# A change to a kernel

A Trainium2 kernel in Tile for eight cores. Each change is traced through the code before it is run; then its result is given, and at the end why.

## The inputs

From the reference program:

~~~python
kernel_name = 'mk_adaln_d1_jaxref_r4_645181'
~~~

The reference program's inputs, by name, type and shape, before any split over the cores:

~~~text
L0_attn_x: bfloat16 [16, 512, 256]
L0_attn_W_in: bfloat16 [512, 256]
L0_attn_W_state: bfloat16 [128, 256]
L0_attn_W_dt: bfloat16 [128, 256]
L0_attn_b_dt: bfloat16 [128]
L0_attn_A_log: bfloat16 [128]
L0_attn_W_C: bfloat16 [256, 128]
L0_attn_D: bfloat16 [256]
L0_attn_W_out: bfloat16 [256, 256]
L0_ffn_W_r: bfloat16 [256, 256]
L0_ffn_W_k: bfloat16 [256, 256]
L0_ffn_W_v: bfloat16 [256, 256]
L0_ffn_mu_r: bfloat16 [256]
L0_ffn_mu_k: bfloat16 [256]
L0_c: bfloat16 [16, 256]
L0_wmod: bfloat16 [256, 1536]
~~~

## The kernel

This version passes the check below. Parts that the changes do not touch are left out, as marked.

~~~python
import math
from concourse import bass, mybir
from concourse.libnrt import PhysicalAddress, get_dma_mask_from_physical, logical_to_physical_core_id
from concourse.masks import make_identity
BF = mybir.dt.bfloat16
F32 = mybir.dt.float32
ACT = mybir.ActivationFunctionType
ALU = mybir.AluOpType
ENG = mybir.EngineType
E10M1 = math.exp(10.0) - 1.0
CHUNKS = [(b, t, 1) for b in range(2) for t in range(0, 512, 128)]
NCH = len(CHUNKS)
# ... lines 13 to 35 stand in the diff
    return {"L0_attn_x": (ax, None, None), "L0_c": (ax, None)}
class Bank:
    def __init__(self, plan, cls):
        self.cls, self.t = cls, None
        plan.banks.append(self)
    def f(self, n=512):
        return self.t[:, 0:n]
# ... lines 43 to 49 stand in the diff
    def op(self, eng, r=(), w=(), bank=(), prio=0.0, at=0.0, after=()):
        o = Op(eng, prio, at, bank, r, w)
        for k in list(r) + list(w):
            if k in self.writer:
                o.preds.add(self.writer[k])
        for k in w:
            o.preds.update(self.readers.get(k, ()))
        o.preds.update(after)
        for k in r:
            self.readers.setdefault(k, []).append(o)
        for k in w:
            self.writer[k] = o
            self.readers[k] = []
        o.preds.discard(o)
        self.ops.append(o)
        return o
    def run(self, banks, fill):
# ... lines 67 to 72 stand in the diff
                    fill()
                continue
# ... lines 75 to 81 stand in the diff
def act(n, psum=True, ptr=0):
    return n / 1.2 + (51.0 if psum else 93.0) + 93.0 * ptr
def pe(n, m=1):
    return m * max(n * 0.52, 27.0)
def kernel(tc, ins, outs):
    nc = tc.nc
    V, S, G, T = nc.vector, nc.scalar, nc.gpsimd, nc.tensor
    x = ins["L0_attn_x"]
    out = outs[0]
    P = Plan()
    op = P.op
    with (
        tc.sbuf_pool(name="w", bufs=1) as wp,
        tc.psum_pool(name="ps", bufs=1) as pp,
        tc.manual_schedule(),
    ):
        def wt(name, shape, dt=BF):
            return wp.tile(shape, dt, name=name)
        banks = {c: [pp.tile([128, 1024] if c == "pt" else [128, 512], BF if c == "pt" else F32, name=f"{c}{i}") for i in range(n)] for c, n in PSUM_BANKS.items()}
        xq = [wt(f"x{q}", [128, 2, 256]) for q in range(4)]
# ... lines 102 to 113 left out
        def load_x(q):
            v = x[q // 2, 256 * (q % 2):256 * (q % 2) + 256, :]
            nc.sync.dma_start(out=xq[q][:], in_=v.rearrange("(j p) d -> p j d", j=2))
        def load_mod(a, b):
            nc.sync.dma_start(out=wmod[:, :, a * 256:b * 256], in_=rows("L0_wmod")[:, :, a * 256:b * 256])
        for ko, e in enumerate((S, nc.sync)):
            e.dma_start(out=cT[:, ko, :], in_=ins["L0_c"][:, ko * 128:(ko + 1) * 128].rearrange("b p -> p b"))
        S.preload_act_table_set("silu_and_others")
        load_x(0)
        load_x(1)
        load_mod(0, 2)
        nc.sync.dma_start(out=w_sd[:, 0, :], in_=ins["L0_attn_W_state"][:, :])
        nc.sync.dma_start(out=w_sd[:, 1, :], in_=ins["L0_attn_W_dt"][:, :])
        nc.sync.dma_start(out=w_in[:, 0:2], in_=rows("L0_attn_W_in")[:, 0:2])
        load_x(2)
        load_x(3)
        nc.sync.dma_start(out=w_in[:, 2:4], in_=rows("L0_attn_W_in")[:, 2:4])
        nc.sync.dma_start(out=w_o[:], in_=rows("L0_attn_W_out"))
        load_mod(2, 6)
        nc.sync.dma_start(out=w_c[:], in_=rows("L0_attn_W_C"))
        nc.sync.dma_start(out=w_k[:], in_=rows("L0_ffn_W_k"))
        nc.sync.dma_start(out=w_r[:], in_=rows("L0_ffn_W_r"))
        nc.sync.dma_start(out=w_v[:], in_=rows("L0_ffn_W_v"))
        AT = dict(x0=3200., c=2750., x1=3930., mod0=4430., ws=4750., wd=4950., wu=5450., x2=5900., x3=6350., wg=6750., wo=7130., mod1=8720., wc=9080., wk=9450., wr=9850., wv=10250., alog=4450., dmu=5950.)
        ident = wt("ident", [128, 128])
# ... lines 139 to 144 stand in the diff
        for b in range(2):
            G.memset(h2T[b][:, :, 0:2], 0.0)
        for i, n in enumerate(["L0_attn_b_dt", "L0_attn_A_log"]):
            G.dma_start(out=small[:, i:i + 1], in_=ins[n][:].rearrange("(p o) -> p o", o=1))
        for i, n in enumerate(["L0_attn_D", "L0_ffn_mu_r", "L0_ffn_mu_k"]):
            G.dma_start(out=small[:, 2 + 2 * i:4 + 2 * i], in_=ins[n][:].rearrange("(k p) -> p k", p=128))
        scal = wt("scal", [128, 8], F32)
        omu = wt("omu", [128, 4], F32)
        b_dt = scal[:, 0:1]
        def fill():
            t = banks["po"][PSUM_BANKS["po"] - 1]
            T.matmul(t[:, 0:128], ident[:], ident[:], start=True, stop=True)
        th_c = wt("th_c", [128, 4], F32)
        cTf = cT[:].rearrange("p k b -> p (k b)")
        sc = wt("sc", [128, 2, 3, 2])
        tv = th_c[:].rearrange("p (k b) -> p k b", k=2)
        o_tanh = op({"act": (97., lambda: S.activation(out=th_c[:], in_=cTf, func=ACT.Tanh, scale=0.5))}, w=["thc"], at=AT["c"])
        op({"dve": (73., lambda: V.scalar_tensor_tensor(out=th_c[:], in0=th_c[:], scalar=1.0, in1=cTf, op0=ALU.add, op1=ALU.mult))}, r=["thc"], w=["thc"])
        for i in range(3):
            op({"dve": (71., lambda i=i: V.tensor_copy(sc[:, :, i, :], tv))}, r=["thc"], w=[f"sc{i}"])
            if i < 2:
                op({"dve": (73., lambda i=i: V.tensor_tensor(out=tv, in0=tv, in1=sc[:, :, i, :], op=ALU.subtract))}, r=[f"sc{i}"], w=["thc"])
        SC = ["sc0", "sc1", "sc2"]
        def mod_cols(m0, m1, name, at, plus):
            n = 2 * (m1 - m0)
            ps = Bank(P, "pm")
            t3 = wt(name + "3", [128, n, 3, 2], F32)
            r = wt(name, [128, n, 2], F32)
            def mm():
                for s in range(n):
                    for ko in range(2):
                        c0 = m0 * 256 + s * 128
                        T.matmul(ps.t[:, 6 * s:6 * s + 6], wmod[:, ko, c0:c0 + 128], sc[:, ko].rearrange("p i b -> p (i b)"), start=ko == 0, stop=ko == 1)
            op({"pe": (pe(6, 2 * n), mm)}, r=SC, w=[name + "p"], bank=[ps], at=at)
            op({"dve": (dve(6 * n), lambda: V.tensor_scalar(out=t3[:].rearrange("p s i b -> p (s i b)"), in0=ps.f(6 * n), scalar1=0.5, scalar2=None, op0=ALU.mult)),
                "act": (act(6 * n), lambda: S.mul(t3[:].rearrange("p s i b -> p (s i b)"), ps.f(6 * n), 0.5))}, r=[name + "p"], w=[name + "3"], bank=[ps])
            def add(e, a, b, o):
                return lambda: e.tensor_tensor(out=o, in0=a, in1=b, op=ALU.add)
            op({"dve": (80., add(V, t3[:, :, 2, :], t3[:, :, 1, :], r[:]))}, r=[name + "3"], w=[name])
# ... lines 184 to 202 stand in the diff
            xh = wt(name + "xh", [128, n, 256])
            for j in range(n):
                op({"dve": (335., lambda j=j: V.bn_stats(out=st[:, j, :], in_=src[:, j, :]))}, r=[key], w=[f"{name}s{j}"], prio=prio, at=at)
            for j in range(n):
                op({"dve": (75., lambda j=j: V.bn_aggr(out=mv[:, j, :], in_=st[:, j, :]))}, r=[f"{name}s{j}"], w=[f"{name}m{j}"], prio=prio)
            ms = [f"{name}m{j}" for j in range(n)]
# ... lines 209 to 215 stand in the diff
                    V.tensor_scalar(out=xh[:, j, :], in0=src[:, j, :], scalar1=mv[:, j, 0:1], scalar2=rs[:, j:j + 1], op0=ALU.subtract, op1=ALU.mult)
                def fg(j=j):
                    G.tensor_scalar(out=nm[:, j:j + 1], in0=mv[:, j, 0:1], scalar1=rs[:, j:j + 1], scalar2=-1.0, op0=ALU.mult, op1=ALU.mult)
                    G.tensor_scalar(out=xh[:, j, :], in0=src[:, j, :], scalar1=rs[:, j:j + 1], scalar2=nm[:, j:j + 1], op0=ALU.mult, op1=ALU.add)
                op({"dve": (256. if bf else 323., fv), "pool": (815., fg)}, r=[key, name + "r"] + ms, w=[f"{name}x{j}"], prio=prio)
            return xh
        def transposes(xh, n, name, prio):
            ps = Bank(P, "pt")
            for j in range(n):
                def f(j=j):
                    for h in range(2):
                        T.transpose(ps.t[:, h * 128 * n + j * 128:h * 128 * n + (j + 1) * 128], xh[:, j, h * 128:(h + 1) * 128], ident[:])
                op({"pe": (pe(128, 2), f)}, r=[f"{name}x{j}"], w=[f"{name}T{j}"], bank=[ps], prio=prio)
            return ps
        def affine(o, i, n, s, b):
            return {"act": (act(n, True, 2), lambda: S.activation(out=o, in_=i(), func=ACT.Identity, scale=s, bias=b)),
                    "dve": (dve(n, 2, 2), lambda: V.tensor_scalar(out=o, in0=i(), scalar1=s, scalar2=b, op0=ALU.mult, op1=ALU.add))}
        def copyout(o, i, n, bf=False):
            return {"act": (act(n), lambda: S.copy(o, i())), "dve": (dve(n, 2 if bf else 1), lambda: V.tensor_copy(o, i()))}
        def scaleout(o, i, n, s, bf=False, ptr=1):
            return {"act": (act(n, True, ptr), lambda: S.mul(o, i(), s)), "dve": (dve(n, 2 if bf else 1, ptr), lambda: V.tensor_scalar(out=o, in0=i(), scalar1=s, scalar2=None, op0=ALU.mult))}
        def wtrans(src, name, at, k0=0):
            p = Bank(P, "pt")
            def f():
                for ci in range(2):
                    for r in range(2):
# ... lines 242 to 247 stand in the diff
        sg = [wt(f"sg{b}", [128, 2, 512]) for b in range(2)]
        wgT = wt("wgT", [128, 2, 256])
        wsT = wt("wsT", [128, 2, 256])
        wbd = wt("wbd", [128, 2, 256])
        wgp = wtrans(w_in, "wgp", AT["wg"], 2)
        op(copyout(wgT[:].rearrange("p a b -> p (a b)"), lambda: wgp.f(), 512, True), r=["wgp"], w=["wgT"], bank=[wgp])
        wsp = Bank(P, "pt")
        for k in range(2):
            def f(k=k):
                for eo in range(2):
                    T.transpose(wsp.t[:, eo * 256 + k * 128:eo * 256 + (k + 1) * 128], w_sd[:, k, eo * 128:(eo + 1) * 128], ident[:])
            op({"pe": (pe(128, 2), f)}, w=[f"wsp{k}"], bank=[wsp], at=AT["wd" if k else "ws"])
        op(copyout(wsT[:].rearrange("p a b -> p (a b)"), lambda: wsp.f(), 512, True), r=["wsp0", "wsp1"], w=["wsT"], bank=[wsp])
        wbp = Bank(P, "pm")
        for do in range(2):
            def f(do=do):
                for eo in range(2):
                    T.matmul(wbp.t[:, do * 256:(do + 1) * 256], w_in[:, eo, do * 128:(do + 1) * 128], wsT[:, eo, :], start=eo == 0, stop=eo == 1)
            op({"pe": (pe(256, 2), f)}, r=["wsT"], w=[f"wbp{do}"], bank=[wbp], at=AT["wu"])
# ... lines 267 to 273 stand in the diff
                   r=["moda", f"a{q}T0", f"a{q}T1"], w=[f"hT{q}{h}"], bank=[ps])
        def HT(b, t0, n):
            return [f"hT{2 * b + q}{h}" for q in range(t0 // 256, (t0 + n + 255) // 256) for h in range(2)]
        def silu_gate(q, after):
            b, t0 = q // 2, 256 * (q % 2)
            pg = Bank(P, "pm")
            def f():
                for h in range(2):
                    for do in range(2):
# ... lines 283 to 292 stand in the diff
        L.append(op({"act": (95., lambda: S.activation(out=sp[:, 2:3], in_=sp[:, 1:2], func=ACT.Exp))}, r=["sp1"], w=["sp2"], after=[o_set6]))
        L.append(op({"act": (95., lambda: S.activation(out=sp[:, 3:4], in_=sp[:, 2:3], func=ACT.Ln, bias=1.0))}, r=["sp2"], w=["sp3"], after=[o_set6]))
        op({"dve": (130., lambda: V.tensor_scalar(out=nrate[:], in0=sp[:, 0:1], scalar1=sp[:, 3:4], scalar2=-1.0, op0=ALU.add, op1=ALU.mult))}, r=["sp0", "sp3"], w=["nrate"])
# ... lines 296 to 301 stand in the diff
                pd = pb = Bank(P, "pm")
                off = n
            i = f"{b}{t0}"
            def f(b=b, t0=t0, n=n, pd=pd):
                for do in range(2):
                    T.matmul(pd.f(n), wbd[:, do, 128:256], hT[b][:, do, t0:t0 + n], start=do == 0, stop=do == 1)
            op({"pe": (pe(n, 2), f)}, r=["wbd0", "wbd1"] + HT(b, t0, n), w=["pd" + i], bank=[pd])
            def f(b=b, t0=t0, n=n, pb=pb, off=off):
                for do in range(2):
# ... lines 311 to 335 stand in the diff
            for r in range(2):
                T.transpose(wcp.t[:, r * 128:(r + 1) * 128], w_c[:, r, :], ident[:])
# ... lines 338 to 376 stand in the diff
            b, t0, n = CHUNKS[k]
            ov = out[b::2, t0:t0 + n * 128, :].rearrange("r (j p) d -> j p r d", p=128)
            for arm in tc.SwitchCoreId([ENG.Pool, ENG.SP], n=512):
                rank = arm.logical % 8
                base = arm.logical - rank
                node = arm.node_id_4
                ph = [logical_to_physical_core_id(base + r, node, trn_type="TRN2") for r in range(8)]
                tgt = PhysicalAddress.from_phys(ph[0], node_id=node)
                mask = [get_dma_mask_from_physical(ph[r], ph[0]) if r else 0 for r in range(8)]
                if rank == 0:
                    cc.wait_entry_barrier(synchronizes=[gath[k][:]])
                    cc.wait_inc(cc.sems[k], sum(bin(m).count("1") for m in mask), acquire=[gath[k][:]])
                    for j in range(n):
                        nc.sync.dma_start(out=ov[j, :, 0], in_=mine[k][:, j])
                        nc.sync.dma_start(out=ov[j, :, 1:8], in_=gath[k][:, 1:8, j])
                else:
                    cc.remote_dma(gath[k][:, rank], mine[k][:], remote_sem=cc.sems[k], pid=tgt.pnc, routing_id=tgt.rid, dma_engine_mask=mask[rank])
        last_send = None
        for k, (b, t0, n) in enumerate(CHUNKS):
            N = n * 128
            pr_ = 6000.0 * (NCH - 1 - k)
            xv = xq[2 * b + t0 // 256][:, (t0 // 128) % 2:(t0 // 128) % 2 + n]
            po, py, pk, pr, pv = Bank(P, "po"), Bank(P, "pm"), Bank(P, "pm"), Bank(P, "pm"), Bank(P, "pm")
            zT = wt(f"zT{k}", [128, 2, N])
            x1 = wt(f"x1{k}", [128, n, 256])
            kr = wt(f"kr{k}", [128, 2, N])
# ... lines 403 to 425 stand in the diff
            for h in range(2):
                op(affine(H[:, h, 2 + t0:2 + t0 + N], lambda ps=ps, h=h, N=N: ps.t[:, h * N:(h + 1) * N], N, modb[:, 4 + h, b:b + 1], modb[:, 2 + h, b:b + 1]),
                   r=["modb"] + [f"b{k}T{j}" for j in range(n)], w=[f"H{k}{h}"], bank=[ps], prio=pr_)
            hk = [f"H{kk}{h}" for kk in ((k, k - 1) if t0 else (k,)) for h in range(2)]
            for h in range(2):
                def f(h=h, t0=t0, N=N, pk=pk, H=H):
                    A, B = ab["k"]
                    o = pk.t[:, h * N:(h + 1) * N]
                    for ci in range(2):
# ... lines 435 to 444 stand in the diff
                    o = pr.t[:, j * 256:(j + 1) * 256]
                    s0 = t0 + j * 128
                    for ci in range(2):
                        T.matmul(o, H[:, ci, 2 + s0:2 + s0 + 128], A[:, ci, :], start=ci == 0, stop=False)
                        T.matmul(o, H[:, ci, 1 + s0:1 + s0 + 128], B[:, ci, :], start=False, stop=ci == 1)
                op({"pe": (pe(256, 4), f)}, r=hk + ["Ar0", "Ar1", "Br0", "Br1"], w=[f"r{k}{j}"], bank=[pr], prio=pr_)
            op({"act": (act(n * 256), lambda n=n, pr=pr, th=th: S.activation(out=th[:], in_=pr.f(n * 256), func=ACT.Tanh, scale=0.5))}, r=[f"r{k}{j}" for j in range(n)], w=[f"th{k}"], bank=[pr], prio=pr_, after=[o_set18])
            def f(k=k, b=b, n=n, pv=pv, ka=ka):
                for j in range(n):
                    for ci in range(2):
                        T.matmul(pv.t[:, j * 256:(j + 1) * 256], ka[:, ci, j * 128:(j + 1) * 128], wvg[:, ci, b, :], start=ci == 0, stop=ci == 1)
            op({"pe": (pe(256, 2 * n), f)}, r=[f"ka{k}", "wvg0", "wvg1"], w=[f"v{k}"], bank=[pv], prio=pr_)
            op({"dve": (dve(256 * n), lambda n=n, rv=rv, th=th, pv=pv: V.scalar_tensor_tensor(out=rv[:], in0=th[:], scalar=1.0, in1=pv.f(n * 256), op0=ALU.add, op1=ALU.mult))}, r=[f"th{k}", f"v{k}"], w=[f"rv{k}"], bank=[pv], prio=pr_)
            def fin(e, k=k, rv=rv, x1=x1):
                return lambda: e.tensor_tensor(out=mine[k][:].rearrange("p j e -> p (j e)"), in0=rv[:], in1=x1[:].rearrange("p j e -> p (j e)"), op=ALU.add)
            op({"dve": (dve(256 * n, 2), fin(V)), "pool": (1217. if n == 2 else 679., fin(G))}, r=[f"rv{k}", f"x1{k}"], w=[f"mine{k}"], prio=pr_)
            last_send = op({"pool": (600., lambda k=k: send(k))}, r=[f"mine{k}"], w=[f"sent{k}"], prio=pr_, after=[last_send] if last_send else [])
        with tc.collective(replica_groups=[list(range(8))], shared_outs=[g[:] for g in gath], sems=NCH) as cc:
            P.run(banks, fill)
~~~

## The check

Each version is built for the chip and then run in the instruction-level simulator with its race detector on. The run must end, and the outputs must be finite and agree with the reference within bounds. A version can fail by a data race, a semaphore race, a deadlock, NaN or inf, wrong values, a read of memory that it has not written, or a refusal by the build. The simulator fills memory that was never written with NaN and refuses most reads of bytes that still belong to an earlier tile. Tile gives a tile its slot at its first write; tiles of one tag take their slots in the order in which the code first writes them, while other ready work may be reordered; a deadlock over slots is found when the kernel is built.

## Change 1, to the kernel above

~~~diff
--- before.py
+++ after.py
@@ -13,23 +13,27 @@
 SEGS = [(0, 0, 256), (0, 256, 256), (1, 0, 512)]
 ENGS = ("pe", "dve", "act", "pool")
 ORDER = [
-    2, 5, 262, 9, 85, 89, 13, 93, 97, 103, 17, 129, 21, 137, 25, -37, 28, 265, 133, 34, 273, 269, 56, 278, 60, 109, 37, 107, 141, -4, 116, 41, 177, 173,
-    185, 147, 45, 181, 221, 66, 217, -5, 76, 82, 112, 126, 122, -7, 68, 153, 229, 191, 225, 48, 149, 235, 239, 193, 74, -5, 160, -1, 156, 197, 54, 169,
-    165, 288, 298, 428, 434, 204, 200, 241, 437, 320, 421, 282, 441, 285, 214, 445, 451, 455, 459, 301, 248, 330, 209, 306, 310, -3, 244, 257, -7, 480,
-    333, 292, 463, 338, 486, 503, 499, 253, 324, -2, 352, 489, 342, 362, 465, 313, 493, 548, 508, 522, 425, 504, 528, 317, 365, 345, 388, 471, 513, 356,
-    475, 479, 370, 374, 526, -2, 688, 517, 386, -4, 412, 600, 604, 377, 394, 349, 396, 583, 402, 381, 692, 868, 609, 612, 697, 538, 571, 780, 873, 546,
-    700, 542, 579, 617, 621, 705, 575, 584, 404, 534, 864, 562, 876, 418, 625, 785, 709, 776, 788, 956, 881, 1044, 631, 713, 719, 410, 723, 633, 554, 594,
-    558, 588, 961, 952, 793, 636, 646, 1049, 797, 1220, 1132, 964, 969, 801, 642, 1040, 1225, 566, 1052, 652, 598, 648, 658, 885, 1057, 724, 730, 1216,
-    1228, 889, 661, 664, 734, 973, 670, 807, 809, 977, 1061, 672, 895, 677, 740, 812, 822, 736, 983, 752, 746, 818, 683, 897, 1137, 1128, 900, 749, 758,
-    1065, 985, 1140, 760, 828, 906, 687, 1233, 824, 988, 840, 910, 1145, 765, 834, 1149, 994, 916, 769, 998, 912, 837, 1153, 846, 922, 1237, 1071, 1073,
-    775, 848, 853, 857, 1000, 1004, 928, 1010, 1076, 925, 936, 1241, 934, 1016, 1159, 1013, 863, 1161, 1164, 1086, 1247, 1024, 1082, 1022, 941, 945, 1092,
-    1088, 1104, 1169, 1029, 1033, 1174, 1098, 1249, 1110, 1101, 1180, 1176, 1112, 1252, 1186, 1117, 1258, 1262, 1192, 1198, 1189, 1121, 1200, 1264, 951,
-    1039, 1268, 1274, 1127, 1205, 1280, 1286, 1209, 1277, 1288, 1293, 1297, 1215, 1303,
+    2, 30, 5, 9, -35, 60, 93, 64, 89, 13, 141, 17, 281, 101, 97, 648, 106, 110, 285, 21, 25, 137, 113, 289, 145, 70, 149, 154, 740, 32, 38, 158, 185, 189,
+    41, 193, 233, -2, 120, 80, 72, 86, 45, 237, -4, 52, 78, 119, 124, 58, 294, 49, 197, 202, 241, 245, 206, 133, 250, 254, 167, -10, 172, 163, -3, 168,
+    298, 182, 129, -3, 304, 314, 444, 209, 216, 257, 437, 261, 215, 220, 177, 450, 551, 317, 537, 453, 547, 543, 301, 457, -2, 264, 268, 273, 336, 563,
+    230, 226, 559, 277, 461, 481, 308, 1108, -96, 592, 465, 565, 441, 322, 469, 475, 346, 349, 487, 597, 611, 326, 329, 368, 378, 489, 381, 354, 358, 386,
+    390, 402, 372, 568, 496, 502, 573, 333, 340, 361, 495, 615, 479, 623, 631, 627, 505, 412, 404, 365, 513, 410, 517, 511, -31, 524, 393, 553, 397, 607,
+    652, 657, 579, 619, 418, 520, 530, 534, 744, 420, 749, 836, 661, 632, 841, 591, 928, 1020, 664, 1112, 933, 426, 1025, 670, 673, 845, 677, 755, 756,
+    762, 765, 1117, 642, 769, 601, 587, 636, 646, 924, 1029, 939, 832, 848, 854, 428, 434, 683, 685, 940, 946, 1204, 1016, 688, 698, 694, 1032, 1038, 857,
+    1121, 1124, 775, 777, 780, 790, 786, 1296, 861, 583, 704, 700, 710, 714, 1292, 716, 722, 949, 1129, 953, 1041, 1209, 867, 1200, 869, 1133, 959, 961,
+    1045, 796, 792, 801, 872, 878, 724, 1137, 729, 964, 1301, 1215, 1216, 1221, 1225, 1051, 882, 735, 739, 974, 806, 970, 808, 814, 884, 888, 893, 1143,
+    816, 897, 821, 1053, 825, 831, 900, 906, 1305, 908, 913, 1229, 976, 1056, 1066, 980, 985, 989, 1062, 1145, 992, 1308, 998, 917, 1072, 1148, 1313,
+    1317, 1235, 1158, 923, 1239, 1000, 1005, 1154, 1068, 1321, 1009, 1015, 1084, 1090, 1077, 1160, 1164, 1169, 1327, 1240, 1250, 1246, 1175, 1083, 1092,
+    1176, 1097, 1101, 1329, 1184, 1182, 1256, 1252, 1332, 1342, 1338, 1189, 1193, 1268, 1261, 1266, 1276, 1274, 1281, 1285, 1107, 1199, 1344, 1348, 1360,
+    1353, 1358, 1366, 1368, 1373, 1377, 1291, 1383,
 ]
 BANK_OF = [
-    0, 0, 0, 1, 1, 1, 0, 1, 2, 0, 1, 0, 1, 0, 0, 2, 3, 0, 2, 3, 0, 1, 1, 0, 1, 3, 3, 1, 0, 0, 0, 1, 3, 1, 0, 0, 0, 3, 3, 2, 0, 1, 1, 0, 1, 2, 1, 0, 1, 2,
-    3, 0, 3, 1, 0, 3, 2, 1, 3, 0, 0, 2, 0, 2, 1, 1, 1, 1, 0, 3, 2, 0,
+    0, 0, 0, 1, 1, 0, 1, 0, 2, 0, 1, 3, 2, 1, 2, 2, 3, 1, 1, 0, 0, 1, 1, 0, 0, 0, 1, 2, 1, 1, 1, 3, 0, 2, 1, 0, 1, 1, 0, 3, 2, 1, 0, 0, 0, 1, 2, 0, 1, 3,
+    3, 0, 2, 1, 0, 1, 1, 0, 3, 0, 1, 0, 1, 2, 0, 1, 0, 3, 3, 1, 2, 0,
 ]
+DFOLD = True
+SPLIT = False
+RSA = (0, 1, 2, 3)
 PSUM_BANKS = {"pt": 2, "po": 2, "pm": 4}
 def input_shard_spec():
     ax = ("core_a", "core_b", "hbm")
@@ -43,7 +47,9 @@
 class Op:
     def __init__(self, eng, prio, at, banks, r, w):
         self.eng, self.prio, self.at, self.banks, self.r, self.w = eng, prio, at, banks, r, w
-        self.preds = set()
+        self.preds, self.skip = set(), None
+    def skipped(self):
+        return self.skip is not None and self.skip[0].on == self.skip[1]
 class Plan:
     def __init__(self):
         self.ops, self.banks, self.writer, self.readers = [], [], {}, {}
@@ -67,6 +73,9 @@
         for b, i in zip(self.banks, BANK_OF):
             b.t = banks[b.cls][i]
         done = set()
+        on = {v // 4: ENGS[v % 4] for v in ORDER if v >= 0}
+        for i, o in enumerate(self.ops):
+            o.on = on[i]
         for v in ORDER:
             if v < 0:
                 for _ in range(-v):
@@ -75,7 +84,8 @@
             o = self.ops[v // 4]
             assert all(p in done for p in o.preds)
             done.add(o)
-            o.eng[ENGS[v % 4]][1]()
+            if not o.skipped():
+                o.eng[o.on][1]()
         assert len(done) == len(self.ops)
 def dve(n, mode=1, ptr=0):
     return 62.0 + n / 0.96 / mode + 59.0 * ptr
@@ -139,6 +149,8 @@
         make_identity(nc, ident[:])
         mhalf = wt("mhalf", [128, 4], F32)
         G.memset(mhalf[:], -0.5)
+        eps = wt("eps", [128, 1], F32)
+        G.memset(eps[:], 1e-5)
         zero = wt("zero", [128, 1], F32)
         G.memset(zero[:], 0.0)
         h2T = [wt(f"h2T{b}", [128, 2, 514]) for b in range(2)]
@@ -184,19 +196,19 @@
             op({"dve": (80., add(V, r[:], t3[:, :, 0, :], r[:]))}, r=[name, name + "3"], w=[name])
             op({"dve": (71., lambda: V.tensor_scalar(out=r[:, plus:plus + 2, :], in0=r[:, plus:plus + 2, :], scalar1=1.0, scalar2=None, op0=ALU.add))}, r=[name], w=[name])
             return r
-        def gate(v, key, name):
+        def gate(v, key, name, f):
             a = wt(name, [128, 2, 2], F32)
             t = wt(name + "t", [128, 2, 2], F32)
             op({"pool": (185., lambda: G.tensor_scalar(out=t[:], in0=v, scalar1=0.0, scalar2=0.5, op0=ALU.is_ge, op1=ALU.subtract)),
                 "dve": (72., lambda: V.tensor_scalar(out=t[:], in0=v, scalar1=0.0, scalar2=0.5, op0=ALU.is_ge, op1=ALU.subtract))}, r=[key], w=[name + "t"])
             op({"pool": (150., lambda: G.tensor_tensor(out=a[:], in0=t[:], in1=v, op=ALU.mult)),
                 "dve": (72., lambda: V.tensor_tensor(out=a[:], in0=t[:], in1=v, op=ALU.mult))}, r=[key, name + "t"], w=[name])
-            op({"pool": (185., lambda: G.tensor_scalar(out=a[:], in0=a[:], scalar1=0.125, scalar2=4.0, op0=ALU.max, op1=ALU.mult)),
-                "dve": (72., lambda: V.tensor_scalar(out=a[:], in0=a[:], scalar1=0.125, scalar2=4.0, op0=ALU.max, op1=ALU.mult))}, r=[name], w=[name])
+            op({"pool": (185., lambda: G.tensor_scalar(out=a[:], in0=a[:], scalar1=0.125, scalar2=4.0 * f, op0=ALU.max, op1=ALU.mult)),
+                "dve": (72., lambda: V.tensor_scalar(out=a[:], in0=a[:], scalar1=0.125, scalar2=4.0 * f, op0=ALU.max, op1=ALU.mult))}, r=[name], w=[name])
             op({"pool": (150., lambda: G.tensor_tensor(out=a[:], in0=t[:], in1=a[:], op=ALU.mult)),
                 "dve": (72., lambda: V.tensor_tensor(out=a[:], in0=t[:], in1=a[:], op=ALU.mult))}, r=[name, name + "t"], w=[name])
             return a
-        def norm(src, key, n, name, prio, at=0.0, bf=False):
+        def norm(src, key, n, name, prio, at=0.0, bf=False, after=None):
             st = wt(name + "st", [128, n, 6], F32)
             mv = wt(name + "mv", [128, n, 2], F32)
             rs = wt(name + "rs", [128, n], F32)
@@ -209,7 +221,11 @@
             def pw():
                 G.tensor_scalar(out=rs[:], in0=mv[:, :, 1], scalar1=1e-5, scalar2=None, op0=ALU.add)
                 G.tensor_tensor(out=rs[:], in0=rs[:], in1=mhalf[:, 0:n], op=ALU.pow)
-            op({"pool": (280. + 345. + 160. * n, pw)}, r=ms, w=[name + "r"], prio=prio)
+            if after:
+                op({"act": (95., lambda: S.activation(out=rs[:], in_=mv[:, :, 1], func=ACT.Ln, bias=eps[:]))}, r=ms, w=[name + "r"], prio=prio, after=after)
+                o_rs.append(op({"act": (95., lambda: S.activation(out=rs[:], in_=rs[:], func=ACT.Exp, scale=-0.5))}, r=[name + "r"], w=[name + "r"], prio=prio, after=after))
+            else:
+                op({"pool": (280. + 345. + 160. * n, pw)}, r=ms, w=[name + "r"], prio=prio)
             nm = wt(name + "nm", [128, n], F32)
             for j in range(n):
                 def fv(j=j):
@@ -242,6 +258,8 @@
                         T.transpose(p.t[:, ci * 256 + r * 128:ci * 256 + (r + 1) * 128], src[:, k0 + r, ci * 128:(ci + 1) * 128], ident[:])
             op({"pe": (pe(128, 4), f)}, w=[name], bank=[p], at=at)
             return p
+        o_set6 = op({"act": (1283., lambda: S.preload_act_table_set("natural_log_exp_and_others"))}, after=[o_tanh])
+        o_rs = []
         moda = mod_cols(0, 2, "moda", AT["mod0"], 2)
         hT = [wt(f"hT{b}", [128, 2, 512]) for b in range(2)]
         hs = [wt(f"hs{b}", [128, 512]) for b in range(2)]
@@ -267,7 +285,7 @@
             op(copyout(wbd[:, do, :], lambda do=do: wbp.t[:, do * 256:(do + 1) * 256], 256), r=[f"wbp{do}"], w=[f"wbd{do}"], bank=[wbp])
         for q in range(4):
             b, t0 = q // 2, 256 * (q % 2)
-            xh = norm(xq[q], f"x{q}", 2, f"a{q}", 0.0, AT[f"x{q}"], True)
+            xh = norm(xq[q], f"x{q}", 2, f"a{q}", 0.0, AT[f"x{q}"], True, [o_set6] if q in RSA else None)
             ps = transposes(xh, 2, f"a{q}", 0.0)
             for h in range(2):
                 op(affine(hT[b][:, h, t0:t0 + 256], lambda ps=ps, h=h: ps.t[:, h * 256:(h + 1) * 256], 256, moda[:, 2 + h, b:b + 1], moda[:, h, b:b + 1]),
@@ -283,10 +301,10 @@
                         T.matmul(pg.t[:, h * 256:(h + 1) * 256], wgT[:, do, h * 128:(h + 1) * 128], hT[b][:, do, t0:t0 + 256], start=do == 0, stop=do == 1)
             op({"pe": (pe(256, 4), f)}, r=HT(b, t0, 256) + ["wgT"], w=[f"g{q}"], bank=[pg])
             return op({"act": (act(512), lambda: S.activation(out=sg[b][:, :, t0:t0 + 256], in_=pg.f().rearrange("p (h t) -> p h t", h=2), func=ACT.Silu))}, r=[f"g{q}"], w=[f"sg{q}"], bank=[pg], after=after)
-        o_set6 = op({"act": (1283., lambda: S.preload_act_table_set("natural_log_exp_and_others"))}, after=[o_tanh])
         sp = wt("sp", [128, 4], F32)
         nrate = wt("nrate", [128, 1], F32)
-        L = []
+        L = o_rs[:]
+        o_set = {0: o_set6}
         op({"dve": (70., lambda: V.tensor_copy(scal[:, 0:2], small[:, 0:2]))}, w=["scal"], at=AT["alog"])
         op({"dve": (72., lambda: V.scalar_tensor_tensor(out=sp[:, 1:2], in0=scal[:, 1:2], scalar=-1.0, in1=scal[:, 1:2], op0=ALU.mult, op1=ALU.min))}, r=["scal"], w=["sp1"])
         op({"dve": (72., lambda: V.tensor_scalar(out=sp[:, 0:1], in0=scal[:, 1:2], scalar1=0.0, scalar2=1e-4, op0=ALU.max, op1=ALU.add))}, r=["scal"], w=["sp0"])
@@ -296,6 +314,14 @@
         dec = [wt(f"dec{b}", [128, 512], F32) for b in range(2)]
         ccs = [wt(f"cc{b}", [128, 512], F32) for b in range(2)]
         for b, t0, n in SEGS:
+            if b == 1 and 1 not in o_set and not SPLIT:
+                o_set[1] = o_set6
+                o_silu = []
+            if b == 1 and 1 not in o_set:
+                o_set18 = op({"act": (1283., lambda: S.preload_act_table_set("silu_and_others"))}, after=L)
+                o_silu = [silu_gate(q, [o_set18]) for q in range(2)]
+                o_set[1] = op({"act": (1283., lambda: S.preload_act_table_set("natural_log_exp_and_others"))}, after=o_silu)
+                L = []
             if n == 512:
                 pd, pb, off = Bank(P, "pm"), Bank(P, "pm"), 0
             else:
@@ -311,25 +337,25 @@
                     T.matmul(pb.t[:, off:off + n], wbd[:, do, 0:128], hT[b][:, do, t0:t0 + n], start=do == 0, stop=do == 1)
             op({"pe": (pe(n, 2), f)}, r=["wbd0", "wbd1"] + HT(b, t0, n), w=["pb" + i], bank=[pb])
             d, c_ = dec[b][:, t0:t0 + n], ccs[b][:, t0:t0 + n]
-            L.append(op({"act": (act(n, True, 1), lambda d=d, pd=pd, n=n: S.activation(out=d, in_=pd.f(n), func=ACT.Exp, bias=b_dt))}, r=["pd" + i, "scal"], w=["e" + i], bank=[pd], after=[o_set6]))
+            L.append(op({"act": (act(n, True, 1), lambda d=d, pd=pd, n=n: S.activation(out=d, in_=pd.f(n), func=ACT.Exp, bias=b_dt))}, r=["pd" + i, "scal"], w=["e" + i], bank=[pd], after=[o_set[b]]))
             def cl(e, d=d):
                 return lambda: e.tensor_scalar(out=d, in0=d, scalar1=0.0, scalar2=E10M1, op0=ALU.max, op1=ALU.min)
             op({"dve": (dve(n, 2), cl(V))}, r=["e" + i], w=["e" + i])
-            L.append(op({"act": (act(n, False), lambda d=d: S.activation(out=d, in_=d, func=ACT.Ln, bias=1.0))}, r=["e" + i], w=["e" + i], after=[o_set6]))
-            L.append(op({"act": (act(n, False, 1), lambda d=d: S.activation(out=d, in_=d, func=ACT.Exp, scale=nrate[:]))}, r=["e" + i, "nrate"], w=["d" + i], after=[o_set6]))
+            L.append(op({"act": (act(n, False), lambda d=d: S.activation(out=d, in_=d, func=ACT.Ln, bias=1.0))}, r=["e" + i], w=["e" + i], after=[o_set[b]]))
+            L.append(op({"act": (act(n, False, 1), lambda d=d: S.activation(out=d, in_=d, func=ACT.Exp, scale=nrate[:]))}, r=["e" + i, "nrate"], w=["d" + i], after=[o_set[b]]))
             op({"dve": (dve(n), lambda d=d, c_=c_, pb=pb, off=off, n=n: V.scalar_tensor_tensor(out=c_, in0=d, scalar=-1.0, in1=pb.t[:, off:off + n], op0=ALU.add, op1=ALU.mult))}, r=["d" + i, "pb" + i], w=["cc" + i], bank=[pb])
             op({"dve": (dve(2 * n, 1, 1 if t0 else 0), lambda d=d, c_=c_, b=b, t0=t0, n=n: V.tensor_tensor_scan(out=hs[b][:, t0:t0 + n], data0=d, data1=c_, initial=hs[b][:, t0 - 1:t0] if t0 else 0.0, op0=ALU.mult, op1=ALU.subtract))},
                r=["d" + i, "cc" + i] + ([f"hs{b}{SEGS[SEGS.index((b, t0, n)) - 1][1]}"] if t0 else []), w=["hs" + i])
         def HS(b, t0):
             return [f"hs{b}{s}" for b_, s, n in SEGS if b_ == b and s <= t0 < s + n][0]
         o_set18 = op({"act": (1283., lambda: S.preload_act_table_set("silu_and_others"))}, after=L)
-        for q in range(4):
+        for q in range(2 if SPLIT else 0, 4):
             silu_gate(q, [o_set18])
         op({"dve": (72., lambda: V.tensor_copy(scal[:, 2:8], small[:, 2:8]))}, w=["scal2"], at=AT["dmu"])
         op({"dve": (72., lambda: V.tensor_scalar(out=omu[:], in0=scal[:, 4:8], scalar1=-1.0, scalar2=1.0, op0=ALU.mult, op1=ALU.add))}, r=["scal2"], w=["omu"])
         modb = mod_cols(2, 6, "modb", AT["mod1"], 4)
-        ga = gate(modb[:, 0:2], "modb", "ga")
-        gb = gate(modb[:, 6:8], "modb", "gb")
+        ga = gate(modb[:, 0:2], "modb", "ga", 1.0)
+        gb = gate(modb[:, 6:8], "modb", "gb", 0.5)
         wcT = wt("wcT", [128, 256])
         wcp = Bank(P, "pt")
         def f():
@@ -338,39 +364,56 @@
         op({"pe": (pe(128, 2), f)}, w=["wcp"], bank=[wcp], at=AT["wc"])
         op(copyout(wcT[:], lambda: wcp.t[:, 0:256], 256, True), r=["wcp"], w=["wcT"], bank=[wcp])
         def scaled(src, g, key, name, at):
-            dg = wt(name, [128, 2, 2, 128])
+            sr = wt(name, [128, 2, 2, 256])
             for r in range(2):
                 for b in range(2):
-                    def f(e, r=r, b=b):
-                        return lambda: e.tensor_scalar(out=dg[:, r, b, :], in0=ident[:], scalar1=g[:, r, b:b + 1], scalar2=zero[:], op0=ALU.mult, op1=ALU.add)
-                    op({"dve": (215., f(V)), "pool": (421., f(G))}, r=[key], w=[f"{name}{r}{b}"])
+                    def fd(r=r, b=b):
+                        V.tensor_scalar(out=sr[:, r, b, :], in0=src[:, r, :], scalar1=g[:, r, b:b + 1], scalar2=None, op0=ALU.mult)
+                    def fg(r=r, b=b):
+                        G.tensor_scalar(out=sr[:, r, b, :], in0=src[:, r, :], scalar1=g[:, r, b:b + 1], scalar2=zero[:], op0=ALU.mult, op1=ALU.add)
+                    op({"dve": (dve(256, 4, 1), fd), "pool": (527., fg)}, r=[key], w=[f"{name}{r}{b}"], at=at)
             res = []
             for ci in range(2):
-                ps = Bank(P, "pm")
+                ps = Bank(P, "pt")
                 def f(ci=ci, ps=ps):
-                    pv = ps.f().rearrange("p (b r e) -> p b r e", b=2, r=2)
                     for r in range(2):
-                        T.matmul(pv[:, :, r, :], src[:, r, ci * 128:(ci + 1) * 128], dg[:, r], start=True, stop=True)
-                op({"pe": (pe(256, 2), f)}, r=[f"{name}{r}{b}" for r in range(2) for b in range(2)], w=[f"{name}p{ci}"], bank=[ps], at=at)
+                        for b in range(2):
+                            o = b * 256 + r * 128
+                            T.transpose(ps.t[:, o:o + 128], sr[:, r, b, ci * 128:(ci + 1) * 128], ident[:])
+                op({"pe": (pe(128, 4), f)}, r=[f"{name}{r}{b}" for r in range(2) for b in range(2)], w=[f"{name}p{ci}"], bank=[ps])
                 res.append(ps)
             return res
         wog = wt("wog", [128, 2, 2, 256])
         wod = wt("wod", [128, 2, 2, 256])
         for ci, ps in enumerate(scaled(w_o, ga, "ga", "dgo", AT["wo"])):
-            op(scaleout(wod[:, ci].rearrange("p b e -> p (b e)"), lambda ps=ps: ps.f(), 512, scal[:, 2 + ci:3 + ci]), r=[f"dgop{ci}", "scal2"], w=[f"wod{ci}"], bank=[ps])
-            op(copyout(wog[:, ci].rearrange("p b e -> p (b e)"), lambda ps=ps: ps.f(), 512), r=[f"dgop{ci}"], w=[f"wog{ci}"], bank=[ps])
+            if not DFOLD:
+                op(scaleout(wod[:, ci].rearrange("p b e -> p (b e)"), lambda ps=ps: ps.f(), 512, scal[:, 2 + ci:3 + ci], True), r=[f"dgop{ci}", "scal2"], w=[f"wod{ci}"], bank=[ps])
+            op(copyout(wog[:, ci].rearrange("p b e -> p (b e)"), lambda ps=ps: ps.f(), 512, True), r=[f"dgop{ci}"], w=[f"wog{ci}"], bank=[ps])
+        dh = [wt(f"dh{b}", [128, 2, 512]) for b in range(2)]
+        for q in range(4 if DFOLD else 0):
+            b, t0 = q // 2, 256 * (q % 2)
+            for h in range(2):
+                def f(e, b=b, t0=t0, h=h):
+                    return lambda: e.tensor_scalar(out=dh[b][:, h, t0:t0 + 256], in0=hT[b][:, h, t0:t0 + 256], scalar1=scal[:, 2 + h:3 + h], scalar2=zero[:], op0=ALU.mult, op1=ALU.add)
+                def fd(b=b, t0=t0, h=h):
+                    V.tensor_scalar(out=dh[b][:, h, t0:t0 + 256], in0=hT[b][:, h, t0:t0 + 256], scalar1=scal[:, 2 + h:3 + h], scalar2=None, op0=ALU.mult)
+                op({"dve": (dve(256, 4, 1), fd), "pool": (527., f(G))}, r=[f"hT{q}{h}", "scal2"], w=[f"dh{b}{t0 // 256}{h}"])
         ab = {}
         for nm_, src, o in (("k", w_k, 2), ("r", w_r, 0)):
             p = wtrans(src, f"w{nm_}p", AT["w" + nm_])
-            a_, b_ = wt("wA" + nm_, [128, 2, 256]), wt("wB" + nm_, [128, 2, 256])
+            a_, b_, t_ = wt("wA" + nm_, [128, 2, 256]), wt("wB" + nm_, [128, 2, 256]), wt("wT" + nm_, [128, 2, 256])
+            op(copyout(t_[:].rearrange("p c e -> p (c e)"), lambda p=p: p.f(), 512, True), r=[f"w{nm_}p"], w=[f"T{nm_}"], bank=[p])
             for ci in range(2):
-                i = lambda p=p, ci=ci: p.t[:, ci * 256:(ci + 1) * 256]
-                op(scaleout(a_[:, ci, :], i, 256, scal[:, 4 + o + ci:5 + o + ci], True), r=[f"w{nm_}p", "scal2"], w=[f"A{nm_}{ci}"], bank=[p])
-                op(scaleout(b_[:, ci, :], i, 256, omu[:, o + ci:o + ci + 1], True), r=[f"w{nm_}p", "omu"], w=[f"B{nm_}{ci}"], bank=[p])
+                for ky, d_, m_ in (("A", a_, scal[:, 4 + o + ci:5 + o + ci]), ("B", b_, omu[:, o + ci:o + ci + 1])):
+                    def fd(d_=d_, t_=t_, ci=ci, m_=m_):
+                        V.tensor_scalar(out=d_[:, ci, :], in0=t_[:, ci, :], scalar1=m_, scalar2=None, op0=ALU.mult)
+                    def fg(d_=d_, t_=t_, ci=ci, m_=m_):
+                        G.tensor_scalar(out=d_[:, ci, :], in0=t_[:, ci, :], scalar1=m_, scalar2=zero[:], op0=ALU.mult, op1=ALU.add)
+                    op({"dve": (dve(256, 4, 1), fd), "pool": (527., fg)}, r=[f"T{nm_}", "scal2" if ky == "A" else "omu"], w=[f"{ky}{nm_}{ci}"])
             ab[nm_] = (a_, b_)
         wvg = wt("wvg", [128, 2, 2, 256])
         for ci, ps in enumerate(scaled(w_v, gb, "gb", "dgv", AT["wv"])):
-            op(scaleout(wvg[:, ci].rearrange("p b e -> p (b e)"), lambda ps=ps: ps.f(), 512, 0.5, ptr=0), r=[f"dgvp{ci}"], w=[f"wvg{ci}"], bank=[ps])
+            op(copyout(wvg[:, ci].rearrange("p b e -> p (b e)"), lambda ps=ps: ps.f(), 512, True), r=[f"dgvp{ci}"], w=[f"wvg{ci}"], bank=[ps])
         gath = [wt(f"gath{k}", [128, 8, n, 256]) for k, (b, t0, n) in enumerate(CHUNKS)]
         mine = [wt(f"mine{k}", [128, n, 256]) for k, (b, t0, n) in enumerate(CHUNKS)]
         def send(k):
@@ -403,23 +446,35 @@
             ka = wt(f"ka{k}", [128, 2, N])
             th = wt(f"th{k}", [128, n * 256], F32)
             rv = wt(f"rv{k}", [128, n * 256])
-            def f(k=k, b=b, t0=t0, n=n, po=po):
+            pre = []
+            if not DFOLD:
+                def f(k=k, b=b, t0=t0, n=n, po=po):
+                    for j in range(n):
+                        for do in range(2):
+                            T.matmul(po.t[:, j * 256:(j + 1) * 256], hT[b][:, do, t0 + j * 128:t0 + j * 128 + 128], wod[:, do, b, :], start=j == 0 and do == 0, stop=False)
+                op({"pe": (pe(256, 2 * n), f)}, r=HT(b, t0, N) + ["wod0", "wod1"], w=[f"D{k}"], bank=[po], prio=pr_)
+                pre = [f"D{k}"]
+            def f(n=n, po=po, xv=xv):
                 for j in range(n):
-                    for do in range(2):
-                        T.matmul(po.t[:, j * 256:(j + 1) * 256], hT[b][:, do, t0 + j * 128:t0 + j * 128 + 128], wod[:, do, b, :], start=j == 0 and do == 0, stop=False)
-            op({"pe": (pe(256, 2 * n), f)}, r=HT(b, t0, N) + ["wod0", "wod1"], w=[f"D{k}"], bank=[po], prio=pr_)
+                    T.matmul(po.t[:, j * 256:(j + 1) * 256], ident[:], xv[:, j, :], start=DFOLD and j == 0, stop=False)
+            o_res = op({"pe": (pe(256, n), f)}, r=pre, w=[f"R{k}"], bank=[po], prio=pr_, at=AT[f"x{2 * b + t0 // 256}"])
             def f(k=k, b=b, t0=t0, N=N, py=py):
                 for h in range(2):
                     T.matmul(py.t[:, h * N:(h + 1) * N], wcT[:, h * 128:(h + 1) * 128], hs[b][:, t0:t0 + N], start=True, stop=True)
             op({"pe": (pe(N, 2), f)}, r=[HS(b, t0), "wcT"], w=[f"y{k}"], bank=[py], prio=pr_)
             op({"dve": (dve(2 * N), lambda k=k, b=b, t0=t0, N=N, py=py, zT=zT: V.tensor_tensor(out=zT[:], in0=py.f(2 * N).rearrange("p (h t) -> p h t", h=2), in1=sg[b][:, :, t0:t0 + N], op=ALU.mult))},
                r=[f"y{k}", f"sg{2 * b + t0 // 256}"], w=[f"z{k}"], bank=[py], prio=pr_)
-            def f(k=k, b=b, n=n, po=po, zT=zT):
+            if DFOLD:
+                def zd(e, zT=zT, b=b, t0=t0, N=N):
+                    return lambda: e.tensor_tensor(out=zT[:], in0=zT[:], in1=dh[b][:, :, t0:t0 + N], op=ALU.add)
+                op({"dve": (dve(2 * N, 2), zd(V)), "pool": (1217. if n == 2 else 679., zd(G))}, r=[f"z{k}"] + [f"dh{b}{t0 // 256}{h}" for h in range(2)], w=[f"z{k}"], prio=pr_)
+            def f(k=k, b=b, n=n, po=po, zT=zT, o_res=o_res):
                 for j in range(n):
                     for do in range(2):
-                        T.matmul(po.t[:, j * 256:(j + 1) * 256], zT[:, do, j * 128:(j + 1) * 128], wog[:, do, b, :], start=False, stop=j == n - 1 and do == 1)
-            op({"pe": (pe(256, 2 * n), f)}, r=[f"z{k}", f"D{k}", "wog0", "wog1"], w=[f"o{k}"], bank=[po], prio=pr_)
-            op({"dve": (dve(256 * n), lambda n=n, po=po, x1=x1, xv=xv: V.tensor_tensor(out=x1[:], in0=po.f(n * 256).rearrange("p (j e) -> p j e", j=n), in1=xv, op=ALU.add))}, r=[f"o{k}"], w=[f"x1{k}"], bank=[po], prio=pr_)
+                        T.matmul(po.t[:, j * 256:(j + 1) * 256], zT[:, do, j * 128:(j + 1) * 128], wog[:, do, b, :], start=DFOLD and o_res.skipped() and j == 0 and do == 0, stop=j == n - 1 and do == 1)
+            op({"pe": (pe(256, 2 * n), f)}, r=[f"z{k}", "wog0", "wog1", f"R{k}"], w=[f"o{k}"], bank=[po], prio=pr_)
+            o_res.skip = (op({"dve": (dve(256 * n), lambda n=n, po=po, x1=x1, xv=xv: V.tensor_tensor(out=x1[:], in0=po.f(n * 256).rearrange("p (j e) -> p j e", j=n), in1=xv, op=ALU.add)),
+                              "act": (act(256 * n), lambda n=n, po=po, x1=x1: S.copy(x1[:].rearrange("p j e -> p (j e)"), po.f(n * 256)))}, r=[f"o{k}"], w=[f"x1{k}"], bank=[po], prio=pr_), "dve")
             xh = norm(x1, f"x1{k}", n, f"b{k}", pr_, bf=True)
             ps = transposes(xh, n, f"b{k}", pr_)
             H = h2T[b]
@@ -435,10 +490,16 @@
                         T.matmul(o, A[:, ci, h * 128:(h + 1) * 128], H[:, ci, 2 + t0:2 + t0 + N], start=ci == 0, stop=False)
                         T.matmul(o, B[:, ci, h * 128:(h + 1) * 128], H[:, ci, 1 + t0:1 + t0 + N], start=False, stop=ci == 1)
                 op({"pe": (pe(N, 4), f)}, r=hk + ["Ak0", "Ak1", "Bk0", "Bk1"], w=[f"k{k}{h}"], bank=[pk], prio=pr_ + 1500)
-            op({"act": (act(2 * N), lambda N=N, pk=pk, kr=kr: S.activation(out=kr[:].rearrange("p h t -> p (h t)"), in_=pk.f(2 * N), func=ACT.Relu))}, r=[f"k{k}0", f"k{k}1"], w=[f"kr{k}"], bank=[pk], prio=pr_)
+            def krd(N=N, pk=pk, ka=ka):
+                i = pk.f(2 * N)
+                V.scalar_tensor_tensor(out=ka[:].rearrange("p h t -> p (h t)"), in0=i, scalar=0.0, in1=i, op0=ALU.max, op1=ALU.mult)
             def sq(e, kr=kr, ka=ka):
                 return lambda: e.tensor_tensor(out=ka[:], in0=kr[:], in1=kr[:], op=ALU.mult)
-            op({"dve": (dve(2 * N, 2), sq(V)), "pool": (1217. if n == 2 else 679., sq(G))}, r=[f"kr{k}"], w=[f"ka{k}"], prio=pr_)
+            o_kr = op({"act": (act(2 * N), lambda N=N, pk=pk, kr=kr: S.activation(out=kr[:].rearrange("p h t -> p (h t)"), in_=pk.f(2 * N), func=ACT.Relu)),
+                       "dve": (dve(2 * N), krd)}, r=[f"k{k}0", f"k{k}1"], w=[f"kr{k}"], bank=[pk], prio=pr_)
+            op({"dve": (dve(2 * N, 2), sq(V)), "pool": (1217. if n == 2 else 679., sq(G)),
+                "act": (act(2 * N, False), lambda kr=kr, ka=ka: S.activation(out=ka[:].rearrange("p h t -> p (h t)"), in_=kr[:].rearrange("p h t -> p (h t)"), func=ACT.Square))},
+               r=[f"kr{k}"], w=[f"ka{k}"], prio=pr_).skip = (o_kr, "dve")
             for j in range(n):
                 def f(j=j, t0=t0, pr=pr, H=H):
                     A, B = ab["r"]
~~~

### Trace

1. The hunks in order.
 - ORDER and BANK_OF are replaced; DFOLD=True, SPLIT=False and RSA are added.
 - `Op.skip`/`skipped` and `o.on` are added; `run` drops skipped ops.
 - An `eps` tile is added. `gate` takes a factor f. `norm` gains an Ln/Exp route on ScalarE.
 - `o_set6` moves earlier. A SPLIT branch is added.
 - `scaled` now scales into `sr` and transposes into a "pt" bank.
 - `wod` is gated off and `dh` tiles are added. The A/B weights go through `wT`. `wvg` is a plain copy.
 - Each chunk trades D for R (x through the identity into `po`) and gains `zd`, an "act" choice for x1, a VectorE `krd`, and a skip on the square.

2. Op numbering. With DFOLD, a chunk creates R, y, z, zd, o, x1, four norm ops, T, two H, two k, kr, ka, r, th, v, rv, mine and sent: 23 ops, so 184 for eight chunks. The last ORDER value 1383 is op 345 on pool, which fits `sent7`. Chunk k therefore starts at op 162+23k. Cross-checks: `sent0` is op 184, value 739, present; `sent1` is op 207, value 831, present. The numbering holds.

3. BANK_OF. Banks before the chunks: moda, wgp, wsp, wbp (4), four norm transposes, SEGS 1+1+2, four silu gates, modb, wcp, two for w_o, two wtrans, two for w_v, which makes 24. Each chunk adds po, py, pk, pr, pv and one pt, so 24+48=72 entries, matching 50+22. The po entries at 24, 30, 36, 42, 48, 54, 60, 66 are 0, 1, 1, 0, 1, 0, 1, 0. The pt entries at 29, 35, 41, 47, 53, 59, 65, 71 are 1, 0, 1, 0, 1, 0, 1, 0, all within the two pt banks.

4. Does the Ln/Exp route read written data under the right table? `eps` is filled by `G.memset(eps[:], 1e-5)` ahead of the plan. Both activations come after `o_set6`, and `L = o_rs[:]` makes the switch to silu wait for them. exp(-0.5·ln(v+eps)) equals the old power. Closed.

5. Does the factor stay right? The old `wvg` multiplied by 0.5; now `gb` carries `4.0 * f` with f=0.5. The max with 0.125 happens before the multiply, so the factor is clean. In `scaled`, output offset b*256+r*128 is the transpose of `sr[:, r, b, ci*128:...]`, the old layout in b, r, e. It is bf16 in and bf16 out in a pt bank. It agrees.

6. Does D·h fold correctly? zT + D·hT times `wog` equals the old sum of two products. `dh` key `dh{b}{t0 // 256}{h}` is written for t0 0 and 256 and both halves; for t0=384 the read key uses 1. The add is in place on SBUF, legal for VectorE and GpSimd. Closed.

7. Is a skipped R handled? x1 is op 167+23k. Values 670, 762, 854, 946, 1038 end in act (remainder 2), so R runs for chunks 0 to 4. Values 1129, 1221, 1313 are dve, so R is skipped for 5 to 7 and the o matmul takes `start=DFOLD and o_res.skipped() and j == 0 and do == 0`, while x1 adds `xv`. `o.on` is filled before the loop, so the test at o is sound. The flags themselves close.

8. What else writes `po` while R is held there? R depends on no key (`r=pre`, empty), so ORDER may place it very early. `fill` does
 `t = banks["po"][PSUM_BANKS["po"] - 1]` and `T.matmul(t[:, 0:128], ident[:], ident[:], start=True, stop=True)`,
 which is po bank 1. The plan's keys do not know about fills; each negative ORDER entry runs `fill()` that many times.
 - Chunk 0: R is 648, in po 0, which fills do not touch.
 - Chunk 1: R is op 185, value 740, in po 1, and runs because 762 is act. ORDER reads `154, 740, 32, 38, ...`, then `233, -2, 120`, `-4`, `-10`, `-3`, later `-96` and `-31`, and only then `677, 755, 756, 762`. The value 756 is op 189 on pe, the o matmul of chunk 1.
 So fills write po 1 between R1 and o1.

9. Consequence. The Trainium skill's PSUM page states that a matmul with the first flag clears the written bits over the whole 2 KiB bank on the quadrants it writes, overwrites its own columns, and that no error is raised. After the fills, columns 0:128 hold the identity with bits set, and columns 128:256 hold R1 with bits clear. o1 runs with start=False (R1 is not skipped): it adds onto the identity in columns 0:128 and overwrites the x values in 128:256. `S.copy` then takes `po` as x1 with no `xv` added. The residual x is lost from chunk 1 on all 128 rows, and an identity is added. TensorE writes land in program order, so this happens on every schedule.

10. Was this already present? In the old ORDER, chunks had 22 ops starting at op 150, D0 was 600 in po 1 and came after the last fill `-4`; D1, 688, stood before that fill but in po 0. No open group met a fill there. In the new list, chunks 2 and 4 (832 and 1016, po 1) come after `-31`, so only chunk 1 is hit.

11. Is `krd` legal? kr is op 177+23k: 710 is act for chunk 0, but 801, 893, 985, 1077, 1169, 1261, 1353 are dve. `in0=i` and `in1=i` are both `pk.f(2 * N)`, in PSUM. The PSUM page says VectorE may take at most one tensor input from PSUM; a second is read as zeros without an error. On the chip `ka` would be zero for chunks 1 to 7, again finite and wrong. Whether the builder or simulator objects is not shown.

12. The transposed weights in `wT` are written by `copyout` under `T{nm_}` before both scalings read them, and `zero` exists. No fault there.

13. Ranking. On a chip the overwritten R1 is certain on every schedule, finite and large, since x vanishes from a residual; it also passes into the second norm, mine1 and the output, and through the shifted H read into chunk 2. `krd` points the same way or to a refusal at build. The forecast is finite wrong values, with a build refusal over `krd` as the lesser alternative.

Verdict before the run: it gives wrong values (chance of passing: 6 in 100).

### Result

The version was refused by the build.

~~~text
AssertionError: scalar_tensor_tensor: in0 and in1 cannot both be in PSUM; an instruction reads at most one non-scalar input from PSUM (copy one to SBUF first)
~~~

## Trying a fix

Step 11 already found this: in `krd` both `in0=i` and `in1=i` are `pk.f(2 * N)`, the two PSUM inputs that the message refuses. The repair puts relu into SBUF `kr` and squares that. Steps 8 and 9 name a second fault, fills overwriting R1; value 740 moves behind `-31`.

~~~diff
--- before.py
+++ after.py
@@ -14,9 +14,9 @@
 ENGS = ("pe", "dve", "act", "pool")
 ORDER = [
-    2, 30, 5, 9, -35, 60, 93, 64, 89, 13, 141, 17, 281, 101, 97, 648, 106, 110, 285, 21, 25, 137, 113, 289, 145, 70, 149, 154, 740, 32, 38, 158, 185, 189,
+    2, 30, 5, 9, -35, 60, 93, 64, 89, 13, 141, 17, 281, 101, 97, 648, 106, 110, 285, 21, 25, 137, 113, 289, 145, 70, 149, 154, 32, 38, 158, 185, 189,
     41, 193, 233, -2, 120, 80, 72, 86, 45, 237, -4, 52, 78, 119, 124, 58, 294, 49, 197, 202, 241, 245, 206, 133, 250, 254, 167, -10, 172, 163, -3, 168,
     298, 182, 129, -3, 304, 314, 444, 209, 216, 257, 437, 261, 215, 220, 177, 450, 551, 317, 537, 453, 547, 543, 301, 457, -2, 264, 268, 273, 336, 563,
     230, 226, 559, 277, 461, 481, 308, 1108, -96, 592, 465, 565, 441, 322, 469, 475, 346, 349, 487, 597, 611, 326, 329, 368, 378, 489, 381, 354, 358, 386,
-    390, 402, 372, 568, 496, 502, 573, 333, 340, 361, 495, 615, 479, 623, 631, 627, 505, 412, 404, 365, 513, 410, 517, 511, -31, 524, 393, 553, 397, 607,
+    390, 402, 372, 568, 496, 502, 573, 333, 340, 361, 495, 615, 479, 623, 631, 627, 505, 412, 404, 365, 513, 410, 517, 511, -31, 740, 524, 393, 553, 397, 607,
     652, 657, 579, 619, 418, 520, 530, 534, 744, 420, 749, 836, 661, 632, 841, 591, 928, 1020, 664, 1112, 933, 426, 1025, 670, 673, 845, 677, 755, 756,
     762, 765, 1117, 642, 769, 601, 587, 636, 646, 924, 1029, 939, 832, 848, 854, 428, 434, 683, 685, 940, 946, 1204, 1016, 688, 698, 694, 1032, 1038, 857,
@@ -491,7 +491,7 @@
                         T.matmul(o, B[:, ci, h * 128:(h + 1) * 128], H[:, ci, 1 + t0:1 + t0 + N], start=False, stop=ci == 1)
                 op({"pe": (pe(N, 4), f)}, r=hk + ["Ak0", "Ak1", "Bk0", "Bk1"], w=[f"k{k}{h}"], bank=[pk], prio=pr_ + 1500)
-            def krd(N=N, pk=pk, ka=ka):
-                i = pk.f(2 * N)
-                V.scalar_tensor_tensor(out=ka[:].rearrange("p h t -> p (h t)"), in0=i, scalar=0.0, in1=i, op0=ALU.max, op1=ALU.mult)
+            def krd(N=N, pk=pk, kr=kr, ka=ka):
+                V.tensor_scalar(out=kr[:].rearrange("p h t -> p (h t)"), in0=pk.f(2 * N), scalar1=0.0, scalar2=None, op0=ALU.max)
+                V.tensor_tensor(out=ka[:], in0=kr[:], in1=kr[:], op=ALU.mult)
             def sq(e, kr=kr, ka=ka):
                 return lambda: e.tensor_tensor(out=ka[:], in0=kr[:], in1=kr[:], op=ALU.mult)
~~~

The first instruction of `krd` reads PSUM once and the second reads only SBUF, so the refusal goes; the result equals the ScalarE route, and the skipped square stays skipped. With 740 behind `-31`, no fill meets the open group in po 1, and 756 still follows. ORDER keeps every operation once, and `kr` already had its tile. The remaining risk is another fault behind the early refusal, such as rounding in the weights, which are now scaled in bf16. Chance of passing: 82 in 100.

The patched version passed the check.

The pass confirms that the build accepts the new `krd` and that the values agree in the simulator; the patched version was not run on a chip. The patch cures the operand fault and keeps the VectorE choice and the skipped square, giving up the single-instruction form. Moving 740 delays R1 behind the fills; no run tested that hunk alone. No key orders `fill` against po groups, so a new ORDER could bring the clash back.

## Why change 1 failed

The rule that decides is that a VectorE instruction takes at most one tensor input from PSUM. It is in the Trainium skill's PSUM page, and the builder asserts it when `run` emits an operation whose ORDER entry picks VectorE. Before the change that step had only the ScalarE Relu, with one PSUM input, and the square read `kr` in SBUF.

On a chip. The build refuses this version, so no program exists and nothing reaches a chip.

The trace in hindsight. Step 11 had the cause, but left open "Whether the builder or simulator objects is not shown", and step 13 ranked the finding second, behind wrong values "certain on every schedule". The operand rule on PSUM inputs, broken on a line that ORDER is sure to emit, is met while the kernel is built, before any value exists, so it had to come first.

Step 8 holds on a recount, and step 9 for a chip, but no run shows their fault: the build stopped before any value, and the patched version already has 740 behind the last fill.

To carry over. When a change adds a VectorE alternative for a step that reads a PSUM bank, check whether both tensor inputs lie in PSUM and whether ORDER picks that engine. If so, rank the operand rule ahead of any wrong values.
